# A change to a kernel

A Trainium2 kernel in raw Bass. Each change is traced through the code before it is run; then its result is given, and at the end why.

## The inputs

From the reference program:

~~~python
kernel_name = 'mk_adj_preln_d2_adj_r2_a414c7'
~~~

The reference program's inputs, by name, type and shape:

~~~text
x: float32 [32, 256, 384]
adj: float32 [32, 256, 256]
L0_gnn_W_left: float32 [2, 384, 384]
L0_gnn_W_right: float32 [2, 384, 384]
L0_gnn_W_lin: float32 [2, 384, 384]
L0_gnn_b_lin: float32 [2, 384]
L0_gnn_ln_a: float32 [2, 384]
L0_gnn_ln_b: float32 [2, 384]
L1_gnn_Wq: float32 [384, 384]
L1_gnn_Wk: float32 [384, 384]
L1_gnn_Wv: float32 [384, 384]
L1_gnn_bv: float32 [384]
L1_gnn_Wo: float32 [384, 384]
L1_gnn_bo: float32 [384]
~~~

## The kernel

This version passes the check below. Parts that the changes do not touch are left out, as marked.

~~~python
from contextlib import ExitStack
import concourse.bass as bass
from concourse import mybir
F32 = mybir.dt.float32
F32R = mybir.dt.float32r
ALU = mybir.AluOpType
ACT = mybir.ActivationFunctionType
AX = mybir.AxisListType
P = 128
GRAPHS, NODES, H = 32, 256, 384
LAYERS, HEADS = 2, 12
D = H // HEADS
KC = H // P
NB = NODES // P
HPC = P // D
PAIRS = HEADS * NB // 2
PPC = PAIRS // KC
EPS_PRE = 1e-5
EPS_STD = 1e-3
EPS_SUM = 1e-10
BIG = 3.4e38
TILE = {"T": 0, "G": NB, "H": NB + KC, "U": 2 * NB + KC, "X": 3 * NB + KC}
LAYER_TILES = 4 * NB + KC
SPLITS = NB + KC
PROJ = {("CT", 0): 0, ("CT", 1): 1, ("QK", 0): 2, ("QK", 1): 3, ("V", 0): 4, ("V", 1): 5, ("QK", 2): 6}
PROJ_SPLIT = {("CT", 0): 0, ("CT", 1): 1, ("QK", 0): 2, ("QK", 1): 3, ("QK", 2): 4}
OUT = {("O", 0): 0, ("O", 1): 1, ("O", 2): 2, ("Y", 0): 3, ("Y", 1): 4}
GNN_W = ["left0", "right0", "lin0", "left1", "right1", "lin1"]
WEIGHTS = GNN_W + ["q", "k", "v", "o"]
PROB_BUFS = 3
VECTORS = 8
SPREAD_DMAS = P // D
TENSOR_ORDER = (
# ... lines 34 to 42 left out
SCALAR_ORDER = (
# ... lines 44 to 54 left out
VECTOR_ORDER = (
# ... lines 56 to 68 left out
GPSIMD_ORDER = (
# ... lines 70 to 73 left out
SYNC_ORDER = (
# ... lines 75 to 77 left out
WARM_FIRST = {
    0: (0, 12), 2: (0, 8), 9: (0, 15), 11: (1, 13), 13: (1, 4), 22: (1, 5),
}
WARM_LAST = {
    119: (4, 9), 125: (6, 5), 129: (3, 5), 169: (7, 3),
}
TENSOR_FIRST = (
    (0, "T", 0, 0), (0, "T", 0, 1), (0, "G", 0, 0), (0, "G", 0, 1), (0, "G", 0, 2), (0, "H", 0, 0), (0, "H", 0, 1),
# ... lines 86 to 102 left out
TENSOR_LAST = (
# ... lines 104 to 121 left out
    (2, "P", 11), (1, "V", 0), (2, "O", 2), (1, "V", 1), (1, "S", 0), (2, "Y", 0), (1, "S", 1), (1, "S", 2),
    (1, "S", 3), (1, "QK", 2), (1, "P", 0), (1, "S", 4), (1, "P", 1), (1, "S", 5), (1, "P", 2), (1, "S", 6),
    (1, "S", 7), (1, "P", 3), (2, "Y", 1), (1, "P", 4), (1, "O", 0), (1, "S", 8), (1, "S", 9), (1, "P", 5),
    (1, "S", 10), (1, "S", 11), (1, "P", 6), (1, "P", 7), (1, "P", 8), (1, "O", 1), (1, "P", 9), (1, "P", 10),
    (1, "P", 11), (1, "O", 2), (1, "Y", 0), (1, "Y", 1),
)
SCALAR_FIRST = (
    (0, "W", 0), (0, "W", 1), (0, "T", 0, 0), (0, "T", 0, 1), (0, "G", 0, 0), (0, "W", 2), (0, "G", 0, 1),
    (0, "G", 0, 2), (0, "W", 3), (0, "HH", 0, 0), (0, "HH", 0, 1), (0, "W", 4), (0, "E", 0, 0), (0, "EH", 0, 0),
    (0, "E", 0, 1), (0, "W", 5), (0, "EH", 0, 1), (0, "W", 6), (0, "W", 7), (0, "T", 1, 0), (0, "T", 1, 1),
    (0, "G", 1, 0), (0, "W", 8), (0, "G", 1, 1), (0, "G", 1, 2), (0, "HH", 1, 0), (0, "E", 1, 0), (0, "HH", 1, 1),
    (1, "T", 0, 0), (1, "T", 0, 1), (0, "EH", 1, 0), (0, "E", 1, 1), (0, "W", 9), (0, "EH", 1, 1), (1, "G", 0, 0),
    (1, "G", 0, 1), (1, "G", 0, 2), (0, "CT", 0), (0, "CT", 1), (1, "HH", 0, 0), (1, "HH", 0, 1), (1, "E", 0, 0),
# ... lines 135 to 148 left out
SCALAR_LAST = (
# ... lines 150 to 170 left out
    (2, "P", 7), (2, "SC", 9), (1, "QK", 0), (2, "EX", 11), (2, "P", 8), (2, "SC", 10), (2, "SC", 11), (2, "P", 9),
    (2, "O", 1), (2, "P", 10), (2, "P", 11), (2, "O", 2), (1, "QK", 1), (1, "EX", 0), (1, "EX", 1), (1, "EX", 2),
    (1, "QK", 2), (1, "EX", 3), (1, "P", 0), (1, "P", 1), (1, "EX", 4), (1, "P", 2), (1, "EX", 5), (1, "P", 3),
    (1, "EX", 6), (1, "EX", 7), (1, "P", 4), (1, "EX", 8), (1, "P", 5), (1, "EX", 9), (1, "P", 6), (1, "EX", 10),
    (1, "P", 7), (1, "EX", 11), (1, "P", 8), (1, "O", 0), (1, "O", 1), (1, "P", 9), (1, "P", 10), (1, "P", 11),
    (1, "O", 2),
)
VECTOR_FIRST = (
    (0, "LNXa"), (0, "LNXb"), (0, "W", 0), (0, "T", 0, 0), (0, "T", 0, 1), (0, "W", 1), (0, "W", 2), (0, "G", 0, 0),
    (0, "G", 0, 1), (0, "G", 0, 2), (0, "H", 0, 0), (0, "H", 0, 1), (0, "W", 3), (0, "U", 0, 0), (0, "U", 0, 1),
    (1, "LNXa"), (0, "W", 4), (0, "W", 5), (0, "X", 0, 0), (0, "X", 0, 1), (0, "N", 0, 0), (0, "N", 0, 1),
    (0, "T", 1, 0), (0, "T", 1, 1), (0, "W", 6), (0, "W", 7), (0, "G", 1, 0), (0, "G", 1, 1), (1, "LNXb"),
    (0, "G", 1, 2), (0, "W", 8), (0, "H", 1, 0), (0, "H", 1, 1), (0, "U", 1, 0), (0, "U", 1, 1), (1, "T", 0, 0),
    (1, "T", 0, 1), (0, "W", 9), (1, "G", 0, 0), (0, "X", 1, 0), (0, "X", 1, 1), (0, "N", 1, 0), (0, "N", 1, 1),
# ... lines 185 to 204 left out
VECTOR_LAST = (
# ... lines 206 to 236 left out
    (1, "R", 3), (1, "S", 4), (1, "RS", 3), (1, "A", 4), (1, "S", 5), (1, "R", 4), (1, "RS", 4), (1, "A", 5),
    (1, "S", 6), (1, "R", 5), (1, "S", 7), (1, "RS", 5), (2, "Y", 1), (1, "R", 6), (1, "A", 6), (1, "A", 7),
    (1, "R", 7), (1, "RS", 6), (1, "S", 8), (1, "S", 9), (1, "RS", 7), (1, "A", 8), (1, "R", 8), (1, "A", 9),
    (1, "RS", 8), (1, "S", 10), (1, "R", 9), (1, "A", 10), (1, "RS", 9), (1, "S", 11), (1, "R", 10), (1, "RS", 10),
    (1, "A", 11), (1, "R", 11), (1, "RS", 11), (1, "O", 0), (1, "O", 1), (1, "O", 2), (1, "Y", 0), (1, "Y", 1),
)
GPSIMD_FIRST = (
    (0, "LNXp"), (0, "MASK"), (0, "HL", 0, 0), (0, "HL", 0, 1), (0, "E", 0, 0), (0, "E", 0, 1), (0, "EL", 0, 0),
# ... lines 245 to 252 left out
GPSIMD_LAST = (
# ... lines 254 to 258 left out
    (1, "X", 0, 1), (1, "HL", 1, 0), (2, "ACC"), (1, "E", 1, 0), (1, "HL", 1, 1), (1, "E", 1, 1), (1, "EL", 1, 0),
    (1, "EL", 1, 1), (1, "X", 1, 0), (1, "X", 1, 1), (1, "CLp"), (1, "SC", 0), (1, "SC", 1), (1, "SC", 2),
    (1, "SC", 3), (1, "SC", 4), (1, "SC", 5), (1, "SC", 6), (1, "SC", 7), (1, "SC", 8), (1, "SC", 9), (1, "SC", 10),
    (1, "SC", 11), (1, "ACC"),
)
SYNC_FIRST = (
    (0, "ldx"), (0, "W", 0), (0, "W", 1), (0, "W", 2), (0, "ldan"), (0, "ldat"), (0, "VEC"), (0, "W", 3),
    (0, "W", 4), (1, "ldan"), (0, "ldres"), (0, "W", 5), (1, "ldx"), (0, "W", 6), (0, "W", 7), (0, "ldac"),
    (0, "W", 8), (0, "W", 9), (1, "ldat"), (2, "ldx"), (0, "stack", 0), (1, "ldres"), (0, "stack", 1),
    (0, "stack", 2), (2, "ldan"), (2, "ldat"), (3, "ldx"), (3, "ldan"), (1, "ldac"), (1, "stack", 0), (0, "store"),
    (1, "stack", 1), (2, "ldres"), (1, "stack", 2),
)
SYNC_LAST = (
    (2, "ldat"), (1, "ldan"), (1, "ldx"), (3, "ldac"), (3, "stack", 0), (3, "stack", 1), (4, "store"), (2, "ldres"),
    (1, "ldat"), (3, "stack", 2), (2, "stack", 0), (2, "ldac"), (3, "store"), (2, "stack", 1), (1, "ldres"),
    (2, "stack", 2), (1, "ldac"), (1, "stack", 0), (1, "stack", 1), (1, "stack", 2), (2, "store"), (1, "store"),
)
BANK = {
    ("G", 1, 2): 0, ("O", 0): 0, ("S", 1): 0, ("U", 1, 1): 0, ("V", 0): 0, ("X", 0, 0): 0, ("X", 1, 1): 0,
# ... lines 278 to 281 left out
    ("S", 6): 5, ("S", 9): 5, ("T", 1, 1): 5, ("X", 1, 0): 5, ("G", 0, 1): 6, ("S", 11): 6, ("S", 3): 6,
    ("S", 7): 6, ("T", 1, 0): 6, ("U", 0, 0): 6, ("U", 1, 0): 6, ("CT", 0): 7, ("G", 0, 0): 7, ("H", 1, 1): 7,
    ("QK", 0): 7, ("S", 2): 7, ("S", 8): 7, ("T", 0, 0): 7, ("V", 1): 7, ("X", 0, 1): 7,
}
LOOP_BEGIN, LOOP_END = 4, GRAPHS - 1
def tenants():
    last, first, loop, end = {}, [], [], []
    for i, (g, *step) in enumerate(TENSOR_FIRST):
        bank = BANK[tuple(step)]
        first.append((last.get(bank), last.get(WARM_FIRST.get(i, (None, 0))[0])))
        last[bank] = g, tuple(step)
    for n in range(LOOP_BEGIN, LOOP_END):
        before = []
        for behind, *step in TENSOR_ORDER:
            bank = BANK[tuple(step)]
            g, tile = last[bank]
            before.append((n - g, tile))
            last[bank] = n - behind, tuple(step)
        loop.append(before)
    assert all(before == loop[0] for before in loop)
    for i, (back, *step) in enumerate(TENSOR_LAST):
        bank = BANK[tuple(step)]
        end.append((last[bank], last.get(WARM_LAST.get(i, (None, 0))[0])))
        last[bank] = GRAPHS - back, tuple(step)
    return first, loop[0], end
def build(nc, x, adj, adj_t, w, vec, out):
    ctx = ExitStack()
    with ctx:
        def sb(name, shape, dt=F32):
            return ctx.enter_context(nc.sbuf_tensor(name, shape, dt))
        passed = ctx.enter_context(nc.semaphore("passed"))
        class Count:
            def __init__(self, name, per, unit=1):
                self.sem = ctx.enter_context(nc.semaphore(name))
                self.per, self.unit = per, unit
            def at(self, g, k):
                return g * (self.per * self.unit) + k * self.unit
            def due(self, g, k):
                value = self.at(g, k)
                return not isinstance(value, int) or value > 0
# ... lines 322 to 359 left out
        acc = sb("acc", [P, NB, H])
# ... lines 361 to 370 left out
        row_scale = sb("row_scale", [P, 2 * PAIRS])
        prob = sb("prob", [P, PROB_BUFS, 2, NODES])
        prob_t = sb("prob_t", [P, NB, HPC, NODES])
        oT_hi = sb("oT_hi", [P, KC, NODES], F32R)
        oT_lo = sb("oT_lo", [P, KC, NODES], F32R)
        banks = [ctx.enter_context(nc.psum_tensor(f"ps_bank{i}", [P, 512], F32)) for i in range(8)]
        vec_loaded = ctx.enter_context(nc.semaphore("vec_loaded"))
# ... lines 378 to 380 left out
        weight_loaded = [ctx.enter_context(nc.semaphore(f"weight_loaded{i}")) for i in range(len(room))]
        weight_hi = ctx.enter_context(nc.semaphore("weight_hi"))
        weight_lo = ctx.enter_context(nc.semaphore("weight_lo"))
        consts = ctx.enter_context(nc.semaphore("consts"))
# ... lines 385 to 389 left out
        out_stored = Count("out_stored", 1, 16)
# ... lines 391 to 393 left out
        def by_layer(name, per):
            return [Count(f"{name}{l}", per) for l in range(LAYERS)]
# ... lines 396 to 419 left out
        out_full = Count("out_full", len(OUT))
        out_free = Count("out_free", len(OUT))
# ... lines 422 to 427 left out
        inv_ready = Count("inv_ready", PAIRS)
        scale_ready = Count("scale_ready", PAIRS)
        prob_ready = Count("prob_ready", PAIRS)
        pT_full = Count("pT_full", PAIRS)
        pT_free = Count("pT_free", PAIRS)
        out_hi = Count("out_hi", KC)
        def tile_index(kind, i):
            return TILE[kind] + i
        def node_cols(s):
            return slice((NB - 1 - s) * P, (NB - s) * P)
        def layer_before(g, l):
            return (g, 0) if l else (g - 1, 1)
        block = ctx.enter_context(nc.Block())
        @block.sync
        def _(sp):
            def load_weight(k):
                if k >= len(room):
                    sp.wait_ge(weight_lo, k - len(room) + 1)
                sp.dma_start(room[k % len(room)], w[k]).then_inc(weight_loaded[k % len(room)], 16)
            def load_x(g):
                l0_tiles = tile_index("T", NB)
                if gnn_full[0].due(g - 1, l0_tiles):
                    sp.wait_ge(gnn_full[0].sem, gnn_full[0].at(g - 1, l0_tiles))
                    sp.sem_inc(passed, 1)
                sp.dma_start(x_in[:, :, :], x[g].rearrange("(s p) h -> p s h", p=P)).then_inc(x_loaded.sem, 16)
            def load_adj_n(g):
                if mask_ready.due(g, 0):
                    sp.wait_ge(mask_ready.sem, mask_ready.at(g, 0))
                    sp.sem_inc(passed, 1)
                sp.dma_start(adj_n[:, :, :], adj[g].rearrange("(s p) j -> p s j", p=P)).then_inc(adjn_loaded.sem, 16)
            def load_adj_tr(g):
                if att_ready[1].due(g, 0):
                    sp.wait_ge(att_ready[1].sem, att_ready[1].at(g, 0))
                    sp.sem_inc(passed, 1)
                sp.dma_start(adj_tr[:, :, :], adj_t[g].rearrange("s p j -> p s j")).then_inc(adjt_loaded.sem, 16)
            def load_adj_c(g):
                if score_free.due(g, 0):
                    sp.wait_ge(score_free.sem, score_free.at(g, 0))
                    sp.sem_inc(passed, 1)
                sp.dma_start(adj_c[:, :, :], adj[g].rearrange("(s p) j -> p s j", p=P))\
                    .then_inc(adjc_loaded.sem, 16)
            def load_residual(g):
                if acc_ready.due(g, 0):
                    sp.wait_ge(acc_ready.sem, acc_ready.at(g, 0))
                    sp.sem_inc(passed, 1)
                    sp.wait_ge(c_normed.sem, c_normed.at(g, 0))
                    sp.sem_inc(passed, 1)
                sp.dma_start(x1[:, :, :], x[g].rearrange("(s p) h -> p s h", p=P)).then_inc(xres_loaded.sem, 16)
            def stack_parts(g, c):
                sp.wait_ge(proj_free.sem, proj_free.at(g, PROJ["QK", c] + 1))
                sp.sem_inc(passed, 1)
                h, pairs = ((g - 1, PAIRS), (g - 1, 2 * PPC), (g, PPC))[c]
                if score_full.due(h, pairs):
                    sp.wait_ge(score_full.sem, score_full.at(h, pairs))
                    sp.sem_inc(passed, 1)
                for d in range(P // D):
                    q_part, k_part = d % 2, 2 + d // 2
                    sp.dma_start(qk_stack[d:P:P // D, c % 2, :, :, :].bitcast(F32),
                                 qk_parts[:, q_part:k_part + 1:k_part - q_part, :].bitcast(F32))\
                        .then_inc(spread[c % 2].sem, 16)
            def store_out(g):
                sp.wait_ge(out_free.sem, out_free.at(g, len(OUT)))
                sp.sem_inc(passed, 1)
                sp.dma_start(out[g].rearrange("(s p) h -> p s h", p=P), acc[:, :, :]).then_inc(out_stored.sem, 16)
            def run(g, step):
                kind = step[0]
                if kind == "ldx":
                    load_x(g)
                elif kind == "ldan":
                    load_adj_n(g)
                elif kind == "ldat":
                    load_adj_tr(g)
                elif kind == "ldres":
                    load_residual(g)
                elif kind == "ldac":
                    load_adj_c(g)
                elif kind == "stack":
                    stack_parts(g, step[1])
                elif kind == "store":
                    store_out(g)
                elif kind == "W":
                    load_weight(step[1])
                elif kind == "VEC":
                    sp.dma_start(vecs[:, :, :].rearrange("p i h -> p (i h)"),
                                 vec[0:1, :].to_broadcast([P, VECTORS * H])).then_inc(vec_loaded, 16)
# ... lines 513 to 516 left out
                    run(n - behind, tuple(step))
            for back, *step in SYNC_LAST:
                run(GRAPHS - back, tuple(step))
            sp.wait_ge(out_stored.sem, out_stored.at(GRAPHS, 0))
            sp.sem_inc(passed, 1)
        @block.gpsimd
        def _(pool):
# ... lines 524 to 528 left out
                last_u = tile_index("U", NB)
# ... lines 530 to 541 left out
            def run(g, step):
                kind = step[0]
                if kind == "LNXp":
                    pool.wait_ge(x_chain.sem, x_chain.at(g, 5))
                    pool.tensor_tensor(x_rstd[:, :], x_var[:, :], power[:, 1, :], ALU.pow)\
                        .then_inc(x_rstd_ready.sem, 1)
                elif kind == "CLp":
                    pool.wait_ge(c_chain.sem, c_chain.at(g, 5))
                    pool.tensor_tensor(c_rstd[:, :], c_var[:, :], power[:, 1, :], ALU.pow)\
                        .then_inc(c_rstd_ready.sem, 1)
                elif kind == "ACC":
                    if isinstance(g, int) and g == 0:
                        pool.wait_ge(vec_loaded, 16)
                    if out_stored.due(g, 0):
                        pool.wait_ge(out_stored.sem, out_stored.at(g, 0))
                    pool.wait_ge(h_next[1].sem, h_next[1].at(g, NB))
                    for s in range(NB):
                        pool.tensor_tensor(acc[:, s, :], x1[:, s, :], b_o, ALU.add)\
                            .then_inc(acc_ready.sem, 1)
                elif kind == "MASK":
                    build_masks(g)
                elif kind == "E":
                    _, l, j = step
                    pool.wait_ge(u_exp[l].sem, u_exp[l].at(g, j + 1))
                    pool.tensor_tensor(att[:, j, 0:NODES], att[:, j, 0:NODES], adj_tr[:, j, :], ALU.mult)\
                        .then_inc(att_ready[l].sem, 1)
                elif kind == "EL":
                    _, l, j = step
                    pool.wait_ge(att_hi_ready[l].sem, att_hi_ready[l].at(g, j + 1))
                    pool.tensor_tensor(att_lo[:, j, :], att[:, j, 0:NODES],
                                       att_hi[:, j, :].bitcast(F32), ALU.subtract).then_inc(att_split[l].sem, 1)
                elif kind == "HL":
                    _, l, s = step
                    pool.wait_ge(lin_hi_ready[l].sem, lin_hi_ready[l].at(g, s + 1))
                    pool.tensor_tensor(h_lin_lo[:, s, :], h_lin[:, s, :],
                                       h_lin_hi[:, s, 0:H].bitcast(F32), ALU.subtract)\
                        .then_inc(lin_split[l].sem, 1)
                elif kind == "X":
                    _, l, s = step
                    pool.wait_ge(z_stats[l].sem, z_stats[l].at(g, 2 * s + 2))
                    pool.tensor_tensor(std[:, s:s + 1], mean_var[:, s, 1:2], power[:, 0, 0:1], ALU.pow)\
                        .then_inc(z_std[l].sem, 1)
                elif kind == "SC":
                    k = step[1]
                    pool.wait_ge(scale_ready.sem, scale_ready.at(g, k + 1))
                    for i in range(2):
                        col = 2 * k + i
                        ins = pool.tensor_scalar(prob[:, k % PROB_BUFS, i, :], prob[:, k % PROB_BUFS, i, :],
                                                 row_scale[:, col:col + 1], None, ALU.mult)
                    ins.then_inc(prob_ready.sem, 1)
            pool.memset(power[:, 0, :], 0.5).then_inc(consts, 1)
            pool.memset(power[:, 1, :], -0.5).then_inc(consts, 1)
            pool.memset(h_lin_hi[:, :, H:H + 2].bitcast(F32), 1.0).then_inc(consts, 1)
# ... lines 595 to 606 left out
        def _(act):
            def run(g, step):
                kind = step[0]
                if kind == "W":
                    k = step[1]
                    act.wait_ge(weight_loaded[k % len(room)], 16 * (k // len(room) + 1))
                    act.activation(w_hi[WEIGHTS[k]][:, :, :].rearrange("p c h -> p (c h)"), room[k % len(room)], ACT.Copy)\
                        .then_inc(weight_hi, 1)
# ... lines 615 to 617 left out
                    last_u = tile_index("U", NB)
                    if gnn_full[m].due(h, last_u):
                        act.wait_ge(gnn_full[m].sem, gnn_full[m].at(h, last_u))
                    act.wait_ge(gnn_full[l].sem, gnn_full[l].at(g, tile_index("T", s) + 1))
# ... lines 622 to 624 left out
                elif kind == "G":
                    _, l, c = step
                    act.wait_ge(gnn_full[l].sem, gnn_full[l].at(g, tile_index("G", c) + 1))
                    act.activation(g_hi[:, c, :], banks[BANK[step]][:, :], ACT.Copy).then_inc(gnn_hi[l].sem, 1)
                elif kind == "E":
                    _, l, j = step
# ... lines 631 to 639 left out
                    act.wait_ge(gnn_free[l].sem, gnn_free[l].at(g, tile_index("H", s) + 1))
# ... lines 641 to 649 left out
                elif kind == "QK":
# ... lines 651 to 656 left out
                    act.activation(qk_parts[:, 0, :], tile[:, 0:NODES], ACT.Copy, scale=0.5 * float(H) ** -0.5)
                    act.activation(qk_parts[:, 2, :], tile[:, NODES:2 * NODES], ACT.Copy).then_inc(proj_hi.sem, 1)
                elif kind == "EX":
                    k = step[1]
                    if pT_full.due(g, k + 1 - PROB_BUFS):
                        act.wait_ge(pT_full.sem, pT_full.at(g, k + 1 - PROB_BUFS))
                    act.wait_ge(score_free.sem, score_free.at(g, k + 1))
                    for i in range(2):
                        col = 2 * k + i
                        ins = act.activation(prob[:, k % PROB_BUFS, i, :], neg_t[:, k % 2, i, :], ACT.Exp,
                                             bias=neg_max[:, col:col + 1], scale=-1.0,
                                             accum_out=row_sum[:, col:col + 1])
                    ins.then_inc(exp_ready.sem, 1)
                elif kind == "SC":
                    k = step[1]
                    act.wait_ge(scale_ready.sem, scale_ready.at(g, k + 1))
                    for i in range(2):
                        col = 2 * k + i
                        ins = act.activation(prob[:, k % PROB_BUFS, i, :], prob[:, k % PROB_BUFS, i, :], ACT.Copy,
                                             scale=row_scale[:, col:col + 1])
                    ins.then_inc(prob_ready.sem, 1)
                elif kind == "P":
                    k = step[1]
                    c, qb, pr = k // PPC, k % PPC // 2, k % 2
                    h, done = (g, OUT["O", c - 1] + 1) if c else (g - 1, OUT["O", KC - 1] + 1)
                    if k % PPC == 0 and out_full.due(h, done):
                        act.wait_ge(out_full.sem, out_full.at(h, done))
                    act.wait_ge(pT_full.sem, pT_full.at(g, k + 1))
                    act.activation(prob_t[:, :, 2 * pr:2 * pr + 2, qb * P:(qb + 1) * P],
                                   banks[BANK[step]][:, :].rearrange("p (a b m) -> p a b m", a=NB, b=2), ACT.Copy)\
                        .then_inc(pT_free.sem, 1)
                elif kind == "O":
                    c = step[1]
                    if c == 0 and out_full.due(g, 0):
                        act.wait_ge(out_full.sem, out_full.at(g, 0))
                    act.wait_ge(out_full.sem, out_full.at(g, OUT[step] + 1))
                    act.activation(oT_hi[:, c, :], banks[BANK[step]][:, 0:NODES], ACT.Copy)\
                        .then_inc(out_hi.sem, 1)
            for g, *step in SCALAR_FIRST:
                run(g, tuple(step))
# ... lines 697 to 702 left out
        def _(dve):
            def pre_norm_stats(g, src, st, mv, var, chain):
                for s in range(NB):
                    dve.bn_stats(st[:, s, :], src[:, s, :]).then_inc(chain.sem, 1)
                for s in range(NB):
                    dve.wait_ge(chain.sem, chain.at(g, s + 1))
                    dve.sem_inc(passed, 1)
                    dve.bn_aggr(mv[:, s, :], st[:, s, :]).then_inc(chain.sem, 1)
                dve.wait_ge(chain.sem, chain.at(g, 4))
                dve.tensor_scalar(var[:, :], mv[:, :, 1:2].rearrange("p s o -> p (s o)"), EPS_PRE, None, ALU.add)\
                    .then_inc(chain.sem, 1)
            def lo_relu(dst, tile, hi, cols, free):
                dve.scalar_tensor_tensor(out=dst[:, :, cols], in0=tile[:, 0:H].rearrange("p (c m) -> p c m", c=KC),
                                         scalar=0.0, in1=hi[:, :, cols].bitcast(F32),
                                         op0=ALU.max, op1=ALU.subtract).then_inc(free.sem, 1)
            def gnn_norm_stats(g, l, s):
                tile = banks[BANK["X", l, s]]
                dve.wait_ge(gnn_full[l].sem, gnn_full[l].at(g, tile_index("X", s) + 1))
# ... lines 721 to 738 left out
                dve.wait_ge(gnn_free[l].sem, gnn_free[l].at(g, tile_index("X", s) + 1))
# ... lines 740 to 749 left out
            def run(g, step):
# ... lines 751 to 791 left out
                    dve.wait_ge(gnn_full[l].sem, gnn_full[l].at(g, tile_index("H", s) + 1))
# ... lines 793 to 796 left out
                    t = tile_index("U", j)
# ... lines 798 to 823 left out
                        dve.wait_ge(out_full.sem, out_full.at(g - 1, OUT["O", KC - 1] + 1))
# ... lines 825 to 827 left out
                elif kind == "S":
# ... lines 829 to 841 left out
                    for i in range(2):
                        col = 2 * k + i
                        ins = dve.tensor_tensor_reduce(neg_t[:, k % 2, i, :],
                                                       banks[BANK[step]][:, i * NODES:(i + 1) * NODES],
                                                       adj_c[:, qb, :], -2.0, BIG, ALU.add, ALU.min,
                                                       neg_max[:, col:col + 1])
                    ins.then_inc(score_free.sem, 1)
                elif kind == "A":
                    k = step[1]
# ... lines 851 to 853 left out
                elif kind == "R":
                    k = step[1]
                    cols = slice(2 * k, 2 * k + 2)
                    dve.wait_ge(exp_ready.sem, exp_ready.at(g, k + 1))
                    dve.reciprocal(inv_sum[:, cols], row_sum[:, cols]).then_inc(inv_ready.sem, 1)
                elif kind == "RS":
                    k = step[1]
# ... lines 861 to 863 left out
                    dve.scalar_tensor_tensor(out=row_scale[:, cols], in0=any_t[:, cols], scalar=0.0,
                                             in1=inv_sum[:, cols], op0=ALU.is_gt, op1=ALU.mult)\
                        .then_inc(scale_ready.sem, 1)
                elif kind == "O":
                    c = step[1]
                    dve.wait_ge(out_hi.sem, out_hi.at(g, c + 1))
                    dve.tensor_tensor(oT_lo[:, c, :], banks[BANK[step]][:, 0:NODES], oT_hi[:, c, :].bitcast(F32),
                                      ALU.subtract).then_inc(out_free.sem, 1)
                elif kind == "Y":
                    s = step[1]
                    dve.wait_ge(acc_ready.sem, acc_ready.at(g, NB))
                    dve.wait_ge(out_full.sem, out_full.at(g, OUT[step] + 1))
                    dve.tensor_tensor(acc[:, s, :], banks[BANK[step]][:, 0:H], acc[:, s, :], ALU.add)\
                        .then_inc(out_free.sem, 1)
            dve.wait_ge(consts, 5)
            for g, *step in VECTOR_FIRST:
# ... lines 880 to 886 left out
        def _(pe):
            def product(dst, stationary, moving, chunks=KC):
                terms = [(c, a, b) for c in range(chunks) for a, b in ((0, 0), (0, 1), (1, 0))]
                for i, (c, a, b) in enumerate(terms):
                    ins = pe.matmul(dst, stationary(a, c), moving(b, c), start=i == 0, stop=i == len(terms) - 1)
                return ins
            hT, cT, gT, oT = (hT_hi, hT_lo), (cT_hi, cT_lo), (g_hi, g_lo), (oT_hi, oT_lo)
            wt = (w_hi, w_lo)
            def wait_for_bank(before):
                if before is None:
                    return
                g, step = before
                kind = step[0]
                if kind in TILE:
                    pe.wait_ge(gnn_free[step[1]].sem, gnn_free[step[1]].at(g, tile_index(kind, step[2]) + 1))
                elif step in PROJ:
                    pe.wait_ge(proj_free.sem, proj_free.at(g, PROJ[step] + 1))
                elif step in OUT:
                    pe.wait_ge(out_free.sem, out_free.at(g, OUT[step] + 1))
                elif kind == "S":
                    pe.wait_ge(score_free.sem, score_free.at(g, step[1] + 1))
                elif kind == "P":
                    pe.wait_ge(pT_free.sem, pT_free.at(g, step[1] + 1))
            def keep_busy(warm, before):
                bank, count = warm
                wait_for_bank(before)
                for _ in range(count):
                    pe.matmul(banks[bank][:, 0:P], ident[:, :], ident[:, :], start=True, stop=True)
            def run(g, step, before):
# ... lines 916 to 919 left out
                if kind == "T":
# ... lines 921 to 926 left out
                    for c in range(KC):
                        ins = pe.transpose(tile[:, c * P:(c + 1) * P], src[:, s, c * P:(c + 1) * P], ident[:, :])
                    ins.then_inc(gnn_full[l].sem, 1)
                elif kind == "G":
                    _, l, c = step
                    if c == 0:
                        pe.wait_ge(gnn_free[l].sem, gnn_free[l].at(g, tile_index("T", NB)))
# ... lines 934 to 949 left out
                        pe.wait_ge(gnn_free[l].sem, gnn_free[l].at(g, tile_index("G", KC)))
# ... lines 951 to 970 left out
                elif kind == "CT":
                    s = step[1]
                    pe.wait_ge(c_normed.sem, c_normed.at(g, s + 1))
                    for c in range(KC):
                        ins = pe.transpose(tile[:, c * P:(c + 1) * P], c_norm[:, s, c * P:(c + 1) * P],
                                           ident[:, :])
                    ins.then_inc(proj_full.sem, 1)
                elif kind == "QK":
                    c = step[1]
                    if c == 0:
                        if first:
                            pe.wait_ge(weight_lo, len(WEIGHTS))
                        pe.wait_ge(proj_free.sem, proj_free.at(g, PROJ["CT", NB - 1] + 1))
                    for i, key in enumerate(("q", "k")):
                        ins = product(tile[:, i * NODES:(i + 1) * NODES],
                                      lambda a, k: wt[a][key][:, k, c * P:(c + 1) * P],
                                      lambda b, k: cT[b][:, k, :])
                    ins.then_inc(proj_full.sem, 1)
                elif kind == "V":
                    s = step[1]
                    product(tile[:, 0:H], lambda a, k: cT[a][:, k, s * P:(s + 1) * P],
                            lambda b, k: wt[b]["v"][:, k, :]).then_inc(proj_full.sem, 1)
                elif kind == "S":
                    k = step[1]
# ... lines 995 to 998 left out
                    for i in range(2):
                        head = 2 * pr + i
                        ins = pe.matmul(tile[:, i * NODES:(i + 1) * NODES],
                                        qk_stack[:, c % 2, head, 0, col:col + P], qk_stack[:, c % 2, head, 1, :],
                                        start=True, stop=True)
                    ins.then_inc(score_full.sem, 1)
                elif kind == "P":
                    k = step[1]
                    pe.wait_ge(prob_ready.sem, prob_ready.at(g, k + 1))
                    for b in range(NB):
                        for i in range(2):
                            col = (2 * b + i) * P
                            ins = pe.transpose(tile[:, col:col + P], prob[:, k % PROB_BUFS, i, b * P:(b + 1) * P],
                                               ident[:, :])
                    ins.then_inc(pT_full.sem, 1)
                elif kind == "O":
                    c = step[1]
                    if c == 0:
                        pe.wait_ge(proj_free.sem, proj_free.at(g, PROJ["V", NB - 1] + 1))
                    pe.wait_ge(pT_free.sem, pT_free.at(g, PPC * (c + 1)))
                    for b in range(NB):
                        for i in range(HPC):
                            head = HPC * c + i
                            ins = pe.matmul(tile[i * D:(i + 1) * D, 0:NODES], v[:, b, head * D:(head + 1) * D],
                                            prob_t[:, b, i, :], start=b == 0, stop=b == NB - 1)
                    ins.then_inc(out_full.sem, 1)
                elif kind == "Y":
                    s = step[1]
                    pe.wait_ge(out_free.sem, out_free.at(g, KC))
                    product(tile[:, 0:H], lambda a, k: oT[a][:, k, s * P:(s + 1) * P],
                            lambda b, k: wt[b]["o"][:, k, :]).then_inc(out_full.sem, 1)
            pe.wait_ge(consts, 5)
            first_before, loop_before, last_before = tenants()
# ... lines 1032 to 1042 left out
def kernel(**inputs):
# ... lines 1044 to 1065 left out
    args = [nc.dram_tensor(k, t.shape, mybir.dt.from_np(t.dtype), kind="ExternalInput").ap() for k, t in arrays.items()]
    args.append(nc.dram_tensor("out", (GRAPHS, NODES, H), F32, kind="ExternalOutput").ap())
# ... lines 1068 to 1070 left out
~~~

## The check

Each version is built for the chip and then run in the instruction-level simulator with its race detector on. The run must end, and the outputs must be finite and agree with the reference within bounds. A version can fail by a data race, a semaphore race, a deadlock, NaN or inf, wrong values, a read of memory that it has not written, or a refusal by the build. The simulator fills memory that was never written with NaN and refuses most reads of bytes that still belong to an earlier tile.

## Change 1, to the kernel above

~~~diff
--- before.py
+++ after.py
@@ -25,6 +25,7 @@
 PROJ = {("CT", 0): 0, ("CT", 1): 1, ("QK", 0): 2, ("QK", 1): 3, ("V", 0): 4, ("V", 1): 5, ("QK", 2): 6}
 PROJ_SPLIT = {("CT", 0): 0, ("CT", 1): 1, ("QK", 0): 2, ("QK", 1): 3, ("QK", 2): 4}
 OUT = {("O", 0): 0, ("O", 1): 1, ("O", 2): 2, ("Y", 0): 3, ("Y", 1): 4}
+OUT_END = {("O", 2, 0): 2, ("O", 2, 1): 3, ("Y", 0, 1): 4, ("Y", 1, 1): 5}
 GNN_W = ["left0", "right0", "lin0", "left1", "right1", "lin1"]
 WEIGHTS = GNN_W + ["q", "k", "v", "o"]
 PROB_BUFS = 3
@@ -79,7 +80,7 @@
     0: (0, 12), 2: (0, 8), 9: (0, 15), 11: (1, 13), 13: (1, 4), 22: (1, 5),
 }
 WARM_LAST = {
-    119: (4, 9), 125: (6, 5), 129: (3, 5), 169: (7, 3),
+    119: (4, 9), 125: (6, 5), 129: (3, 5),
 }
 TENSOR_FIRST = (
     (0, "T", 0, 0), (0, "T", 0, 1), (0, "G", 0, 0), (0, "G", 0, 1), (0, "G", 0, 2), (0, "H", 0, 0), (0, "H", 0, 1),
@@ -122,13 +123,13 @@
     (2, "P", 11), (1, "V", 0), (2, "O", 2), (1, "V", 1), (1, "S", 0), (2, "Y", 0), (1, "S", 1), (1, "S", 2),
     (1, "S", 3), (1, "QK", 2), (1, "P", 0), (1, "S", 4), (1, "P", 1), (1, "S", 5), (1, "P", 2), (1, "S", 6),
     (1, "S", 7), (1, "P", 3), (2, "Y", 1), (1, "P", 4), (1, "O", 0), (1, "S", 8), (1, "S", 9), (1, "P", 5),
-    (1, "S", 10), (1, "S", 11), (1, "P", 6), (1, "P", 7), (1, "P", 8), (1, "O", 1), (1, "P", 9), (1, "P", 10),
-    (1, "P", 11), (1, "O", 2), (1, "Y", 0), (1, "Y", 1),
+    (1, "S", 10), (1, "S", 11), (1, "P", 6), (1, "P", 7), (1, "P", 8), (1, "O", 1), (1, "P", 9), (1, "Y", 0, 0),
+    (1, "P", 10), (1, "Y", 1, 0), (1, "P", 11), (1, "O", 2, 0), (1, "O", 2, 1), (1, "Y", 0, 1), (1, "Y", 1, 1),
 )
 SCALAR_FIRST = (
-    (0, "W", 0), (0, "W", 1), (0, "T", 0, 0), (0, "T", 0, 1), (0, "G", 0, 0), (0, "W", 2), (0, "G", 0, 1),
-    (0, "G", 0, 2), (0, "W", 3), (0, "HH", 0, 0), (0, "HH", 0, 1), (0, "W", 4), (0, "E", 0, 0), (0, "EH", 0, 0),
-    (0, "E", 0, 1), (0, "W", 5), (0, "EH", 0, 1), (0, "W", 6), (0, "W", 7), (0, "T", 1, 0), (0, "T", 1, 1),
+    (0, "W", 0), (0, "T", 0, 0), (0, "T", 0, 1), (0, "W", 1), (0, "W", 2), (0, "G", 0, 0), (0, "W", 3),
+    (0, "G", 0, 1), (0, "W", 4), (0, "G", 0, 2), (0, "W", 5), (0, "HH", 0, 0), (0, "HH", 0, 1), (0, "E", 0, 0),
+    (0, "EH", 0, 0), (0, "E", 0, 1), (0, "EH", 0, 1), (0, "W", 6), (0, "W", 7), (0, "T", 1, 0), (0, "T", 1, 1),
     (0, "G", 1, 0), (0, "W", 8), (0, "G", 1, 1), (0, "G", 1, 2), (0, "HH", 1, 0), (0, "E", 1, 0), (0, "HH", 1, 1),
     (1, "T", 0, 0), (1, "T", 0, 1), (0, "EH", 1, 0), (0, "E", 1, 1), (0, "W", 9), (0, "EH", 1, 1), (1, "G", 0, 0),
     (1, "G", 0, 1), (1, "G", 0, 2), (0, "CT", 0), (0, "CT", 1), (1, "HH", 0, 0), (1, "HH", 0, 1), (1, "E", 0, 0),
@@ -171,14 +172,14 @@
     (2, "P", 7), (2, "SC", 9), (1, "QK", 0), (2, "EX", 11), (2, "P", 8), (2, "SC", 10), (2, "SC", 11), (2, "P", 9),
     (2, "O", 1), (2, "P", 10), (2, "P", 11), (2, "O", 2), (1, "QK", 1), (1, "EX", 0), (1, "EX", 1), (1, "EX", 2),
     (1, "QK", 2), (1, "EX", 3), (1, "P", 0), (1, "P", 1), (1, "EX", 4), (1, "P", 2), (1, "EX", 5), (1, "P", 3),
-    (1, "EX", 6), (1, "EX", 7), (1, "P", 4), (1, "EX", 8), (1, "P", 5), (1, "EX", 9), (1, "P", 6), (1, "EX", 10),
-    (1, "P", 7), (1, "EX", 11), (1, "P", 8), (1, "O", 0), (1, "O", 1), (1, "P", 9), (1, "P", 10), (1, "P", 11),
-    (1, "O", 2),
+    (1, "EX", 6), (1, "EX", 7), (1, "P", 4), (1, "EX", 8), (1, "P", 5), (1, "O", 0), (1, "EX", 9), (1, "P", 6),
+    (1, "EX", 10), (1, "P", 7), (1, "EX", 11), (1, "P", 8), (1, "O", 1), (1, "P", 9), (1, "SC", 11), (1, "P", 10),
+    (1, "P", 11), (1, "O", 2, 0), (1, "O", 2, 1),
 )
 VECTOR_FIRST = (
     (0, "LNXa"), (0, "LNXb"), (0, "W", 0), (0, "T", 0, 0), (0, "T", 0, 1), (0, "W", 1), (0, "W", 2), (0, "G", 0, 0),
-    (0, "G", 0, 1), (0, "G", 0, 2), (0, "H", 0, 0), (0, "H", 0, 1), (0, "W", 3), (0, "U", 0, 0), (0, "U", 0, 1),
-    (1, "LNXa"), (0, "W", 4), (0, "W", 5), (0, "X", 0, 0), (0, "X", 0, 1), (0, "N", 0, 0), (0, "N", 0, 1),
+    (0, "W", 3), (0, "G", 0, 1), (0, "W", 4), (0, "G", 0, 2), (0, "H", 0, 0), (0, "W", 5), (0, "H", 0, 1),
+    (0, "U", 0, 0), (0, "U", 0, 1), (1, "LNXa"), (0, "X", 0, 0), (0, "X", 0, 1), (0, "N", 0, 0), (0, "N", 0, 1),
     (0, "T", 1, 0), (0, "T", 1, 1), (0, "W", 6), (0, "W", 7), (0, "G", 1, 0), (0, "G", 1, 1), (1, "LNXb"),
     (0, "G", 1, 2), (0, "W", 8), (0, "H", 1, 0), (0, "H", 1, 1), (0, "U", 1, 0), (0, "U", 1, 1), (1, "T", 0, 0),
     (1, "T", 0, 1), (0, "W", 9), (1, "G", 0, 0), (0, "X", 1, 0), (0, "X", 1, 1), (0, "N", 1, 0), (0, "N", 1, 1),
@@ -237,8 +238,9 @@
     (1, "R", 3), (1, "S", 4), (1, "RS", 3), (1, "A", 4), (1, "S", 5), (1, "R", 4), (1, "RS", 4), (1, "A", 5),
     (1, "S", 6), (1, "R", 5), (1, "S", 7), (1, "RS", 5), (2, "Y", 1), (1, "R", 6), (1, "A", 6), (1, "A", 7),
     (1, "R", 7), (1, "RS", 6), (1, "S", 8), (1, "S", 9), (1, "RS", 7), (1, "A", 8), (1, "R", 8), (1, "A", 9),
-    (1, "RS", 8), (1, "S", 10), (1, "R", 9), (1, "A", 10), (1, "RS", 9), (1, "S", 11), (1, "R", 10), (1, "RS", 10),
-    (1, "A", 11), (1, "R", 11), (1, "RS", 11), (1, "O", 0), (1, "O", 1), (1, "O", 2), (1, "Y", 0), (1, "Y", 1),
+    (1, "RS", 8), (1, "S", 10), (1, "R", 9), (1, "A", 10), (1, "RS", 9), (1, "O", 0), (1, "S", 11), (1, "R", 10),
+    (1, "RS", 10), (1, "O", 1), (1, "A", 11), (1, "R", 11), (1, "RS", 11), (1, "O", 2, 0), (1, "O", 2, 1),
+    (1, "Y", 0, 1), (1, "Y", 1, 1),
 )
 GPSIMD_FIRST = (
     (0, "LNXp"), (0, "MASK"), (0, "HL", 0, 0), (0, "HL", 0, 1), (0, "E", 0, 0), (0, "E", 0, 1), (0, "EL", 0, 0),
@@ -259,11 +261,11 @@
     (1, "X", 0, 1), (1, "HL", 1, 0), (2, "ACC"), (1, "E", 1, 0), (1, "HL", 1, 1), (1, "E", 1, 1), (1, "EL", 1, 0),
     (1, "EL", 1, 1), (1, "X", 1, 0), (1, "X", 1, 1), (1, "CLp"), (1, "SC", 0), (1, "SC", 1), (1, "SC", 2),
     (1, "SC", 3), (1, "SC", 4), (1, "SC", 5), (1, "SC", 6), (1, "SC", 7), (1, "SC", 8), (1, "SC", 9), (1, "SC", 10),
-    (1, "SC", 11), (1, "ACC"),
+    (1, "ACC"),
 )
 SYNC_FIRST = (
     (0, "ldx"), (0, "W", 0), (0, "W", 1), (0, "W", 2), (0, "ldan"), (0, "ldat"), (0, "VEC"), (0, "W", 3),
-    (0, "W", 4), (1, "ldan"), (0, "ldres"), (0, "W", 5), (1, "ldx"), (0, "W", 6), (0, "W", 7), (0, "ldac"),
+    (0, "W", 4), (0, "W", 5), (1, "ldan"), (0, "ldres"), (1, "ldx"), (0, "W", 6), (0, "W", 7), (0, "ldac"),
     (0, "W", 8), (0, "W", 9), (1, "ldat"), (2, "ldx"), (0, "stack", 0), (1, "ldres"), (0, "stack", 1),
     (0, "stack", 2), (2, "ldan"), (2, "ldat"), (3, "ldx"), (3, "ldan"), (1, "ldac"), (1, "stack", 0), (0, "store"),
     (1, "stack", 1), (2, "ldres"), (1, "stack", 2),
@@ -271,7 +273,8 @@
 SYNC_LAST = (
     (2, "ldat"), (1, "ldan"), (1, "ldx"), (3, "ldac"), (3, "stack", 0), (3, "stack", 1), (4, "store"), (2, "ldres"),
     (1, "ldat"), (3, "stack", 2), (2, "stack", 0), (2, "ldac"), (3, "store"), (2, "stack", 1), (1, "ldres"),
-    (2, "stack", 2), (1, "ldac"), (1, "stack", 0), (1, "stack", 1), (1, "stack", 2), (2, "store"), (1, "store"),
+    (2, "stack", 2), (1, "ldac"), (1, "stack", 0), (1, "stack", 1), (1, "stack", 2), (2, "store"), (1, "store", 0),
+    (1, "store", 1),
 )
 BANK = {
     ("G", 1, 2): 0, ("O", 0): 0, ("S", 1): 0, ("U", 1, 1): 0, ("V", 0): 0, ("X", 0, 0): 0, ("X", 1, 1): 0,
@@ -282,6 +285,7 @@
     ("S", 6): 5, ("S", 9): 5, ("T", 1, 1): 5, ("X", 1, 0): 5, ("G", 0, 1): 6, ("S", 11): 6, ("S", 3): 6,
     ("S", 7): 6, ("T", 1, 0): 6, ("U", 0, 0): 6, ("U", 1, 0): 6, ("CT", 0): 7, ("G", 0, 0): 7, ("H", 1, 1): 7,
     ("QK", 0): 7, ("S", 2): 7, ("S", 8): 7, ("T", 0, 0): 7, ("V", 1): 7, ("X", 0, 1): 7,
+    ("O", 2, 0): 6, ("O", 2, 1): 7, ("Y", 0, 0): 1, ("Y", 0, 1): 1, ("Y", 1, 0): 0, ("Y", 1, 1): 0,
 }
 LOOP_BEGIN, LOOP_END = 4, GRAPHS - 1
 def tenants():
@@ -428,6 +432,8 @@
         inv_ready = Count("inv_ready", PAIRS)
         scale_ready = Count("scale_ready", PAIRS)
         prob_ready = Count("prob_ready", PAIRS)
+        prob_ready_pool = ctx.enter_context(nc.semaphore("prob_ready_pool"))
+        pool_scales = [step[1] for _, *step in GPSIMD_LAST if step[0] == "SC"]
         pT_full = Count("pT_full", PAIRS)
         pT_free = Count("pT_free", PAIRS)
         out_hi = Count("out_hi", KC)
@@ -485,6 +491,10 @@
                     sp.dma_start(qk_stack[d:P:P // D, c % 2, :, :, :].bitcast(F32),
                                  qk_parts[:, q_part:k_part + 1:k_part - q_part, :].bitcast(F32))\
                         .then_inc(spread[c % 2].sem, 16)
+            def store_block(g, s):
+                sp.wait_ge(out_free.sem, out_free.at(g, OUT_END["Y", s, 1] + 1))
+                sp.sem_inc(passed, 1)
+                sp.dma_start(out[g, s * P:(s + 1) * P, :], acc[:, s, :]).then_inc(out_stored.sem, 16)
             def store_out(g):
                 sp.wait_ge(out_free.sem, out_free.at(g, len(OUT)))
                 sp.sem_inc(passed, 1)
@@ -503,6 +513,8 @@
                     load_adj_c(g)
                 elif kind == "stack":
                     stack_parts(g, step[1])
+                elif kind == "store" and len(step) == 2:
+                    store_block(g, step[1])
                 elif kind == "store":
                     store_out(g)
                 elif kind == "W":
@@ -517,7 +529,7 @@
                     run(n - behind, tuple(step))
             for back, *step in SYNC_LAST:
                 run(GRAPHS - back, tuple(step))
-            sp.wait_ge(out_stored.sem, out_stored.at(GRAPHS, 0))
+            sp.wait_ge(out_stored.sem, out_stored.at(GRAPHS, 1))
             sp.sem_inc(passed, 1)
         @block.gpsimd
         def _(pool):
@@ -584,11 +596,9 @@
                 elif kind == "SC":
                     k = step[1]
                     pool.wait_ge(scale_ready.sem, scale_ready.at(g, k + 1))
-                    for i in range(2):
-                        col = 2 * k + i
-                        ins = pool.tensor_scalar(prob[:, k % PROB_BUFS, i, :], prob[:, k % PROB_BUFS, i, :],
-                                                 row_scale[:, col:col + 1], None, ALU.mult)
-                    ins.then_inc(prob_ready.sem, 1)
+                    pair = prob[:, k % PROB_BUFS, :, :]
+                    scale = row_scale[:, 2 * k:2 * k + 2].unsqueeze(2).to_broadcast([P, 2, NODES])
+                    pool.tensor_tensor(pair, pair, scale, ALU.mult).then_inc(prob_ready_pool, 1)
             pool.memset(power[:, 0, :], 0.5).then_inc(consts, 1)
             pool.memset(power[:, 1, :], -0.5).then_inc(consts, 1)
             pool.memset(h_lin_hi[:, :, H:H + 2].bitcast(F32), 1.0).then_inc(consts, 1)
@@ -685,6 +695,10 @@
                     act.activation(prob_t[:, :, 2 * pr:2 * pr + 2, qb * P:(qb + 1) * P],
                                    banks[BANK[step]][:, :].rearrange("p (a b m) -> p a b m", a=NB, b=2), ACT.Copy)\
                         .then_inc(pT_free.sem, 1)
+                elif kind == "O" and len(step) == 3:
+                    c, cols = step[1], slice(step[2] * P, (step[2] + 1) * P)
+                    act.wait_ge(out_full.sem, out_full.at(g, OUT_END[step] + 1))
+                    act.activation(oT_hi[:, c, cols], banks[BANK[step]][:, cols], ACT.Copy).then_inc(out_hi.sem, 1)
                 elif kind == "O":
                     c = step[1]
                     if c == 0 and out_full.due(g, 0):
@@ -864,6 +878,11 @@
                     dve.scalar_tensor_tensor(out=row_scale[:, cols], in0=any_t[:, cols], scalar=0.0,
                                              in1=inv_sum[:, cols], op0=ALU.is_gt, op1=ALU.mult)\
                         .then_inc(scale_ready.sem, 1)
+                elif kind == "O" and len(step) == 3:
+                    c, cols = step[1], slice(step[2] * P, (step[2] + 1) * P)
+                    dve.wait_ge(out_hi.sem, out_hi.at(g, OUT_END[step] + 1))
+                    dve.tensor_tensor(oT_lo[:, c, cols], banks[BANK[step]][:, cols], oT_hi[:, c, cols].bitcast(F32),
+                                      ALU.subtract).then_inc(out_free.sem, 1)
                 elif kind == "O":
                     c = step[1]
                     dve.wait_ge(out_hi.sem, out_hi.at(g, c + 1))
@@ -872,7 +891,8 @@
                 elif kind == "Y":
                     s = step[1]
                     dve.wait_ge(acc_ready.sem, acc_ready.at(g, NB))
-                    dve.wait_ge(out_full.sem, out_full.at(g, OUT[step] + 1))
+                    done = OUT_END[step] if len(step) == 3 else OUT[step]
+                    dve.wait_ge(out_full.sem, out_full.at(g, done + 1))
                     dve.tensor_tensor(acc[:, s, :], banks[BANK[step]][:, 0:H], acc[:, s, :], ALU.add)\
                         .then_inc(out_free.sem, 1)
             dve.wait_ge(consts, 5)
@@ -897,6 +917,8 @@
                     return
                 g, step = before
                 kind = step[0]
+                if kind == "Y" and len(step) == 3:
+                    return
                 if kind in TILE:
                     pe.wait_ge(gnn_free[step[1]].sem, gnn_free[step[1]].at(g, tile_index(kind, step[2]) + 1))
                 elif step in PROJ:
@@ -1004,13 +1026,28 @@
                     ins.then_inc(score_full.sem, 1)
                 elif kind == "P":
                     k = step[1]
-                    pe.wait_ge(prob_ready.sem, prob_ready.at(g, k + 1))
+                    if isinstance(g, int) and g == GRAPHS - 1 and k in pool_scales:
+                        pe.wait_ge(prob_ready_pool, pool_scales.index(k) + 1)
+                    elif isinstance(g, int) and g == GRAPHS - 1:
+                        pe.wait_ge(prob_ready.sem, prob_ready.at(g, sum(i not in pool_scales for i in range(k + 1))))
+                    else:
+                        pe.wait_ge(prob_ready.sem, prob_ready.at(g, k + 1))
                     for b in range(NB):
                         for i in range(2):
                             col = (2 * b + i) * P
                             ins = pe.transpose(tile[:, col:col + P], prob[:, k % PROB_BUFS, i, b * P:(b + 1) * P],
                                                ident[:, :])
                     ins.then_inc(pT_full.sem, 1)
+                elif kind == "O" and len(step) == 3:
+                    _, c, qb = step
+                    cols = slice(qb * P, (qb + 1) * P)
+                    pe.wait_ge(pT_free.sem, pT_free.at(g, PPC * c + 2 * (qb + 1)))
+                    for b in range(NB):
+                        for i in range(HPC):
+                            head = HPC * c + i
+                            ins = pe.matmul(tile[i * D:(i + 1) * D, cols], v[:, b, head * D:(head + 1) * D],
+                                            prob_t[:, b, i, cols], start=b == 0, stop=b == NB - 1)
+                    ins.then_inc(out_full.sem, 1)
                 elif kind == "O":
                     c = step[1]
                     if c == 0:
@@ -1022,6 +1059,16 @@
                             ins = pe.matmul(tile[i * D:(i + 1) * D, 0:NODES], v[:, b, head * D:(head + 1) * D],
                                             prob_t[:, b, i, :], start=b == 0, stop=b == NB - 1)
                     ins.then_inc(out_full.sem, 1)
+                elif kind == "Y" and len(step) == 3:
+                    _, s, part = step
+                    pe.wait_ge(out_free.sem, out_free.at(g, OUT_END["O", 2, s] + 1 if part else KC - 1))
+                    chunks = [KC - 1] if part else list(range(KC - 1))
+                    terms = [(k, a, b) for k in chunks for a, b in ((0, 0), (0, 1), (1, 0))]
+                    for i, (k, a, b) in enumerate(terms):
+                        ins = pe.matmul(tile[:, 0:H], oT[a][:, k, s * P:(s + 1) * P], wt[b]["o"][:, k, :],
+                                        start=part == 0 and i == 0, stop=part == 1 and i == len(terms) - 1)
+                    if part:
+                        ins.then_inc(out_full.sem, 1)
                 elif kind == "Y":
                     s = step[1]
                     pe.wait_ge(out_free.sem, out_free.at(g, KC))
~~~

### Trace

1. The hunks in order.
- `OUT_END` gives indices for split output steps. `WARM_LAST` loses entry 169 (bank 7).
- `TENSOR_LAST`: Y0/Y1 split into parts 0 and 1, O2 split by query block.
- `SCALAR_FIRST`, `VECTOR_FIRST`, `SYNC_FIRST`: weight steps W1 to W5 move.
- `SCALAR_LAST`: O0 earlier, `SC` 11 added, O2 split. `VECTOR_LAST`: O0, O1 earlier, splits. `GPSIMD_LAST`: `SC` 11 gone.
- `SYNC_LAST`: two block stores. `BANK`: O2 halves in 6 and 7, Y0 in 1, Y1 in 0.
- New semaphore `prob_ready_pool`, list `pool_scales`; `store_block`; final wait `out_stored.at(GRAPHS, 1)`.
- Pool `SC` becomes one broadcast `tensor_tensor`. New branches in ACT, DVE and PE; `wait_for_bank` returns early for a split Y.

2. `out_full` for g=31, base 155. PE increments in order O0, O1, (O,2,0), (O,2,1), (Y,0,1), (Y,1,1): 156 to 161. Y part 0 has no increment. ACT waits `OUT_END+1` = 3 and 4, so 158 and 159; DVE Y waits 160 and 161. All match. Graph 32 does not exist, so exceeding `per`=5 meets no later base.

3. `out_hi` base 93: ACT gives 94, 95, 96, 97; DVE waits 96 and 97 for the halves. `out_free` base 155: DVE gives 156 to 161. PE Y part 0 waits 157 (O0, O1), part 1 waits 158 for s=0 and 159 for s=1, and the stores wait 160 and 161. Each half of `oT_hi` and `oT_lo` is written under exactly the columns that block s reads.

4. Final stores. Graphs 0 to 30 give 31*16=496; the two blocks give 32 more, 528. `out_stored.at(GRAPHS, 1)` = 32*16+16 = 528. Two DMAs in flight share the semaphore; the Trainium skill's DMA page warns that a partial value says nothing about which one landed. Does anything wait on a partial value? Pool `ACC` at g=31 waits 496, and the block stores cannot issue before `out_free` 160, which needs `acc_ready` from that `ACC`. Closed.

5. Does (O,2,0) start too early? PPC=4, so it waits `pT_free` at 8+2=10, which is P8 and P9. With `qb = k % PPC // 2`, k=8,9 write columns 0:128 for heads 0 to 3; k=10,11 write 128:256. The first half reads `prob_t[:, b, i, 0:128]` only. The second waits 12. ACT P10 and P11 touch disjoint columns. ACT P8 overwrites c=1 data only after `out_full` 157, i.e. PE O1.

6. PSUM banks. (O,2,0) in bank 6 follows S11, waiting `score_free` 12; (O,2,1) in bank 7 follows S8, waiting 9. PE writing bank 7 beside ACT or DVE reading bank 6 is separate. Within each half, b=0 starts and b=1 stops per 32-partition quadrant, so no `first_mm` clears a neighbour's quadrant.

7. Can the open Y sums be disturbed? Y0 part 0 opens bank 1 and Y1 part 0 bank 0; part 1 continues with start False. Between them run P10, P11 and the O2 halves. O2 is in 6 and 7. The bank 0 row is sorted and goes from ("O", 0) to ("S", 1), so no P is in bank 0. Its tenant for Y1 is O0 of g=31, freed by DVE at 156. The bank 1 entries are among left-out lines; no printed line places P10 or P11 there. The early return in `wait_for_bank` is sound where the predecessor is the same Y's part 0, because PE writes land in issue order. Part 0's own first wait still looks up the old tenant.

8. `SC` handoff. `pool_scales` collects 0 to 10 from the printed rows. Pool increments `prob_ready_pool` to 11; PE P k waits k+1. For k=11 PE waits `prob_ready.at(31, 1)`=373, supplied by ACT `SC` 11 over base 372. Each semaphore has one producing engine. The earlier graphs' `SC` steps printed are on ACT; some order rows are left out.

9. Prob hazards. ACT `SC` 11 rewrites slot 2 after `scale_ready` 12, which follows DVE RS11, R11 and `exp_ready` of EX11. EX11 itself waited `pT_full` 9 (P8, the slot's last reader). Pool reads `row_scale` after its wait. The broadcast operand is [P,2,256] with stride 0 inside, matching `pair`; all SBUF, fp32, legal for Pool. Column 2k+i scales pair member i, as before.

10. Deadlock in the tail. ACT O0 sits before EX9 and needs PE O0, which needs `pT_free` 4 (ACT P3, earlier). EX9 needs PE P6, after S10 and S11; S11's bank needs S7 freed. DVE O0 before S11 needs only ACT O0. PE Y0 part 0 needs DVE O1, which needs ACT O1, then PE O1, `pT_free` 8 and ACT P7. DVE reached O1 after RS10, needing EX10, which ACT issues before P7. ACT `SC` 11 needs RS11, after DVE O1, already satisfiable. P10 needs RS10. No cycle.

11. First-graph reorder. ACT: W0, T, T, W1, W2, G0, W3, G1, W4, G2, W5. DVE: W0, T, T, W1, W2, G0, W3, G1, W4, G2, H0, W5, H1. Does W1 after T lock up? ACT T needs PE T, which needs the DVE norm issued before W0. W0 to W2 still precede G0 on both engines. `load_weight(5)` waits `weight_lo` 6-len(room); even for a room of two this is 4, DVE W3, after G0, which needs nothing from the delayed `(1, "ldan")` or `(0, "ldres")`. ACT `HH` follows W5, while DVE H0, ahead of its own W5, feeds it. Closed on printed lines; some PE waits are left out.

12. Warm-up removal drops only dummy matmuls and their `wait_for_bank`; the other indices 119 to 129 lie before the edited tail. `store_block` reads `acc[:, s, :]`, which DVE completed. DVE Y1 writes the other row block during store 0, disjoint.

13. Weighing: no fault is found. The riskiest new access is Y part 1 accumulating into banks 1 and 0 across other PE work; the `BANK` entries printed and `start=part == 0 and i == 0` close it, with P10 and P11 in bank 1 the unseen remainder. The forecast is a pass.

Verdict before the run: it passes the check (chance of passing: 87 in 100).

### Result

The version passed the check. It also gave the right result on a Trainium2 chip.

## Why change 1 passed

A near version failed with a semaphore race:

~~~text
SemaphoreRace: Activation (I-1978) increments semaphore 168:prob_ready from 383 to 384 and is not ordered after PE (I-7572)'s wait for it >= 383, which can be met by Pool (I-778) (incremented it to 383) and also by this update: on hardware the wait may pass after either.
~~~

From that version to this one:

~~~diff
--- before.py
+++ after.py
@@ -433,4 +433,6 @@
         scale_ready = Count("scale_ready", PAIRS)
         prob_ready = Count("prob_ready", PAIRS)
+        prob_ready_pool = ctx.enter_context(nc.semaphore("prob_ready_pool"))
+        pool_scales = [step[1] for _, *step in GPSIMD_LAST if step[0] == "SC"]
         pT_full = Count("pT_full", PAIRS)
         pT_free = Count("pT_free", PAIRS)
@@ -597,5 +599,5 @@
                     pair = prob[:, k % PROB_BUFS, :, :]
                     scale = row_scale[:, 2 * k:2 * k + 2].unsqueeze(2).to_broadcast([P, 2, NODES])
-                    pool.tensor_tensor(pair, pair, scale, ALU.mult).then_inc(prob_ready.sem, 1)
+                    pool.tensor_tensor(pair, pair, scale, ALU.mult).then_inc(prob_ready_pool, 1)
             pool.memset(power[:, 0, :], 0.5).then_inc(consts, 1)
             pool.memset(power[:, 1, :], -0.5).then_inc(consts, 1)
@@ -1025,5 +1027,10 @@
                 elif kind == "P":
                     k = step[1]
-                    pe.wait_ge(prob_ready.sem, prob_ready.at(g, k + 1))
+                    if isinstance(g, int) and g == GRAPHS - 1 and k in pool_scales:
+                        pe.wait_ge(prob_ready_pool, pool_scales.index(k) + 1)
+                    elif isinstance(g, int) and g == GRAPHS - 1:
+                        pe.wait_ge(prob_ready.sem, prob_ready.at(g, sum(i not in pool_scales for i in range(k + 1))))
+                    else:
+                        pe.wait_ge(prob_ready.sem, prob_ready.at(g, k + 1))
                     for b in range(NB):
                         for i in range(2):
~~~

The easiest place to break is the last graph's `SC` handoff, because scale work is now split: Pool does pairs 0 to 10, ACT does pair 11. The near version let both engines increment `prob_ready`. Its base for graph 31 is 31*12 = 372, so Pool's eleven increments reach 383 and ACT's `SC` 11 makes 384. PE's wait for pair 10 is >= 383. Nothing orders ACT's increment after that wait or after the Pool increments that it counts, so the message says it may be met by Pool's update or by ACT's. The rule comes from the message.

Here `.then_inc(prob_ready_pool, 1)` moves Pool's count to its own semaphore, values 1 to 11, and PE waits `pool_scales.index(k) + 1` for those pairs. For pair 11 the `sum(i not in pool_scales ...)` is 1, so PE waits `prob_ready` 373, which only ACT can supply. Each wait on these two semaphores then has a single producing engine in graph 31. Data order is kept too: `scale_ready` gates both scalers, and EX11 waits for `pT_full` of P8, the last reader of slot 2. The original kernel's last graph had Pool alone scale pairs 0 to 11, so one engine counted there.

The trace in hindsight. Step 8 decided it: Pool reaches 11, PE waits 373 over base 372 for pair 11, and each semaphore has one producing engine. Step 7 left open whether P10 or P11 sits in bank 1, since those `BANK` entries are not printed; the pass settles that no such clash was seen in the simulator, and the chip result was right. Step 12's statement that indices 119 to 129 lie before the edited tail rests on unprinted rows of `TENSOR_LAST`. Step 8's remark on earlier graphs and step 11's start-up order also lean on left-out lines, and the passing run supports both.

To carry over. When a change moves one step of a counted series to another engine, check each wait on that semaphore for a second engine's unordered increment that could also meet it, and recount the values after splitting the semaphore.
